# Rescheduling the pipeline's first slots and last group: half-width Q/K projection units, tail softmax work moved to VectorE, and keep-warm matmuls

A Trainium2 kernel in raw Bass, reviewed for correctness before it was run.

## The reference

~~~python
import numpy as np
import jax
import jax.numpy as jnp
def _softmax(x, axis=-1):
    return jax.nn.softmax(x, axis=axis)
def _gelu(x):
    return jax.nn.gelu(x, approximate=True)
def _silu(x):
    return jax.nn.silu(x)
def _sigmoid(x):
    return jax.nn.sigmoid(x)
def _layernorm(x, axis=-1, eps=1e-05):
    m = jnp.mean(x, axis=axis, keepdims=True)
    v = jnp.var(x, axis=axis, keepdims=True)
    return (x - m) / jnp.sqrt(v + eps)
def _scatter_add(tgt, idx, src, axis=0):
    return tgt.at[idx].add(src)
def _segment_sum(src, seg, n):
    return jax.ops.segment_sum(src, seg, n)
kernel_name = 'mk_adj_resnorm_d1_adj_r2_c26ffe'
def setup_inputs(seed: int=0):
    np.random.seed(seed)
    _w = jnp.asarray
    def _rec_inputs():
        import jax
        import jax.numpy as jnp
        _gk = jax.random.key(seed)
        x = 7.22e-05 + 1 * jax.random.normal(jax.random.fold_in(_gk, 1), (128, 64, 512), jnp.float32)
        _a = jax.random.bernoulli(jax.random.fold_in(_gk, 2), 0.125, (128, 64, 64))
        _a = jnp.logical_or(_a, jnp.eye(64, dtype=bool))
        adj = _a.astype(jnp.int32)
        return (x, adj)
    x, adj = _rec_inputs()
    def _L0_gnn_setup():
        import jax, jax.numpy as jnp
        import numpy as np
        import math
        D_MODEL = 512
        N_HEADS = 16
        D_HEAD = D_MODEL // N_HEADS
        B, S = (4, 1024)
        key = jax.random.key(seed)
        ks = jax.random.split(key, 10)
        x = jax.random.normal(ks[0], (B, S, D_MODEL), dtype=jnp.float32)
        mask = jax.random.randint(ks[1], (B, S, S), 0, 2, dtype=jnp.int32)
        eye = jnp.eye(S, dtype=jnp.int32)[None]
        mask = jnp.maximum(mask, eye)
        std = 1.0 / math.sqrt(D_MODEL)
        Wq = jax.random.normal(ks[2], (D_MODEL, D_MODEL), dtype=jnp.float32) * std
        Wk = jax.random.normal(ks[3], (D_MODEL, D_MODEL), dtype=jnp.float32) * std
        Wv = jax.random.normal(ks[4], (D_MODEL, D_MODEL), dtype=jnp.float32) * std
        Wo = jax.random.normal(ks[5], (D_MODEL, D_MODEL), dtype=jnp.float32) * std
        bq = jnp.zeros((D_MODEL,), dtype=jnp.float32)
        bk = jnp.zeros((D_MODEL,), dtype=jnp.float32)
        bv = jnp.zeros((D_MODEL,), dtype=jnp.float32)
        bo = jnp.zeros((D_MODEL,), dtype=jnp.float32)
        return {'x': x, 'mask': mask, 'Wq': Wq, 'bq': bq, 'Wk': Wk, 'bk': bk, 'Wv': Wv, 'bv': bv, 'Wo': Wo, 'bo': bo}
    _L0_gnn_all = _L0_gnn_setup()
    _L0_gnn_in = {k: v for k, v in _L0_gnn_all.items() if k in ('Wq', 'bq', 'Wk', 'bk', 'Wv', 'bv', 'Wo', 'bo')}
    del _L0_gnn_all
    return {'x': x, 'adj': adj, 'L0_gnn_Wq': _L0_gnn_in['Wq'], 'L0_gnn_bq': _L0_gnn_in['bq'], 'L0_gnn_Wk': _L0_gnn_in['Wk'], 'L0_gnn_bk': _L0_gnn_in['bk'], 'L0_gnn_Wv': _L0_gnn_in['Wv'], 'L0_gnn_bv': _L0_gnn_in['bv'], 'L0_gnn_Wo': _L0_gnn_in['Wo'], 'L0_gnn_bo': _L0_gnn_in['bo']}
def reference(x, adj, L0_gnn_Wq, L0_gnn_bq, L0_gnn_Wk, L0_gnn_bk, L0_gnn_Wv, L0_gnn_bv, L0_gnn_Wo, L0_gnn_bo):
    import jax
    import jax.numpy as jnp
    def _L0_gnn_ref(x, mask, Wq, bq, Wk, bk, Wv, bv, Wo, bo):
        import jax, jax.numpy as jnp
        import numpy as np
        import math
        D_MODEL = 512
        N_HEADS = 16
        D_HEAD = D_MODEL // N_HEADS
        B, S = (4, 1024)
        b, s, _ = x.shape
        scale = 1.0 / math.sqrt(D_HEAD)
        def heads(t):
            return t.reshape(b, s, N_HEADS, D_HEAD).transpose(0, 2, 1, 3)
        q = heads(x @ Wq + bq)
        k = heads(x @ Wk + bk)
        v = heads(x @ Wv + bv)
        scores = jnp.einsum('bhqd,bhkd->bhqk', q, k) * scale
        scores = jnp.where(mask[:, None] == 0, -jnp.inf, scores)
        attn = jax.nn.softmax(scores, axis=-1)
        out = jnp.einsum('bhqk,bhkd->bhqd', attn, v)
        out = out.transpose(0, 2, 1, 3).reshape(b, s, D_MODEL)
        return out @ Wo + bo
    x = _layernorm(x + _L0_gnn_ref(x, adj, L0_gnn_Wq, L0_gnn_bq, L0_gnn_Wk, L0_gnn_bk, L0_gnn_Wv, L0_gnn_bv, L0_gnn_Wo, L0_gnn_bo), axis=-1)
    return x
_drawn_inputs = setup_inputs
def setup_inputs(seed=0):
    import zlib
    import numpy as np
    out = dict(_drawn_inputs(seed))
    spreads = {'L0_gnn_bq': (0.0, 0.1),
     'L0_gnn_bk': (0.0, 0.1),
     'L0_gnn_bv': (0.0, 0.1),
     'L0_gnn_bo': (0.0, 0.1)}
    factors = {}
    for name, (base, spread) in spreads.items():
        noise = np.random.default_rng([zlib.crc32(name.encode()), seed]).standard_normal(out[name].shape)
        drawn = base * np.exp(spread * noise) if base else spread * noise
        out[name] = jnp.asarray(drawn.astype(out[name].dtype))
    for name, factor in factors.items():
        out[name] = (out[name] * factor).astype(out[name].dtype)
    return out
~~~

## The kernel before

This version passed the check below.

~~~python
from contextlib import ExitStack
import concourse.bass as bass
from concourse import mybir
F32 = mybir.dt.float32
F32R = mybir.dt.float32r
I32 = mybir.dt.int32
ALU = mybir.AluOpType
ACT = mybir.ActivationFunctionType
AX_X = mybir.AxisListType.X
P = 128
GRAPHS, NODES, D = 128, 64, 512
HEADS = 16
DH = D // HEADS
KC = D // P
HC = P // DH
SQ = 32
TILES = GRAPHS * NODES // P
GT = 4
GROUPS = TILES // GT
SCALE = float(DH) ** -0.5
EPS = 1e-5
MASKED = -3.0e38
DMA = 16
LOOP = 2 * GT
START = [("k", 0), ("q", 2), ("k", 1), ("q", 3), ("k", 2), ("k", 3)]
WARM_UP = 9
def wait_for(eng, sem, count):
    if not isinstance(count, int) or count > 0:
        eng.wait_ge(sem, count)
def attention_kernel(nc, xt_dram, x_dram, adj_dram, w_dram, b_dram, out_dram):
    ctx = ExitStack()
    with ctx:
        def sb(name, shape, dt=F32):
            return ctx.enter_context(nc.sbuf_tensor(name, shape, dt))
        def sem(name):
            return ctx.enter_context(nc.semaphore(name))
        w_hi = [sb(f"w{n}_hi", [P, KC, D], F32R) for n in "qkvo"]
        w_lo = [sb(f"w{n}_lo", [P, KC, D], F32R) for n in "qkvo"]
        x_raw = sb("x_raw", [P, 2, KC, D])
        x_hi = sb("x_hi", [P, 2, KC, D], F32R)
        x_lo = sb("x_lo", [P, 2, KC, D], F32R)
        qt = sb("qt", [P, 2, KC, D])
        kt = sb("kt", [P, 2, KC, D])
        v = sb("v", [P, 2, D])
        row = sb("row", [P, 4, D])
        soft = sb("soft", [P, 2, HEADS * NODES])
        pt = sb("pt", [P, HEADS, NODES])
        ot_hi = sb("ot_hi", [P, KC, P], F32R)
        ot_lo = sb("ot_lo", [P, KC, P], F32R)
        adj = sb("adj", [P, 2, GT, NODES], I32)
        bias = sb("bias", [P, 2, GT, NODES])
        bq = sb("bq", [P, KC])
        bk = sb("bk", [P, KC])
        bv = sb("bv", [P, D])
        bo = sb("bo", [P, D])
        top = sb("top", [P, 2, HEADS])
        total = sb("total", [P, 2, HEADS])
        inverse = sb("inverse", [P, 2, HEADS])
        stats = sb("stats", [P, 2, 6])
        moments = sb("moments", [P, 2, 2])
        shifted = sb("shifted", [P, 2, 1])
        rstd = sb("rstd", [P, 2, 1])
        eps = sb("eps", [P, 1])
        minus_half = sb("minus_half", [P, 1])
        psum_s = ctx.enter_context(nc.psum_tensor("psum_s", [P, 4, D], F32))
        psum_o = ctx.enter_context(nc.psum_tensor("psum_o", [P, 2, D], F32))
        psum_v = ctx.enter_context(nc.psum_tensor("psum_v", [P, D], F32))
        psum_k = ctx.enter_context(nc.psum_tensor("psum_k", [P, D], F32))
        psum_y, psum_q = psum_o[:, 0], psum_o[:, 1]
        wq_in = [sem(f"wq_in{n}") for n in range(KC)]
        wk_in = [sem(f"wk_in{n}") for n in range(KC)]
        x0_in = [sem(f"x0_in{n}") for n in range(KC)]
        w_in = {2: sem("wv_in"), 3: sem("wo_in")}
        b_in = sem("b_in")
        x_in = [sem("x_in0"), sem("x_in1")]
        adj_in = [sem("adj_in0"), sem("adj_in1")]
        row_in = [sem(f"row_in{n}") for n in range(4)]
        stored = [sem(f"stored{n}") for n in range(4)]
        w_hi_done = sem("w_hi_done")
        w_lo_done = sem("w_lo_done")
        const_done, warm_done = sem("const_done"), sem("warm_done")
        x_hi_done = sem("x_hi_done")
        x_lo_done = sem("x_lo_done")
        q_proj, k_proj = sem("q_proj"), sem("k_proj")
        q_done, k_done = sem("q_done"), sem("k_done")
        bias_done = sem("bias_done")
        v_proj, v_done = sem("v_proj"), sem("v_done")
        scored = sem("scored")
        masked = sem("masked")
        topped = sem("topped")
        centred = sem("centred")
        exped = sem("exped")
        summed = sem("summed")
        inverted = sem("inverted")
        normed = sem("normed")
        squares_done = sem("squares_done")
        pt_done = sem("pt_done")
        mixed = sem("mixed")
        ot_hi_done = sem("ot_hi_done")
        ot_lo_done = sem("ot_lo_done")
        y_proj = sem("y_proj")
        row_biased = sem("row_biased")
        row_added = sem("row_added")
        row_stats = sem("row_stats")
        row_moments = sem("row_moments")
        row_shifted = sem("row_shifted")
        row_rstd = sem("row_rstd")
        row_done = sem("row_done")
        pe_went_on, dve_went_on, pool_went_on = sem("pe_went_on"), sem("dve_went_on"), sem("pool_went_on")
        w_raw = [qt[:, 1], kt[:, 1], row[:, :, :], soft[:, :, :].rearrange("p a (c n) -> p (a c) n", n=D)]
        def by_head(ap):
            return ap.rearrange("p (h k) -> p h k", k=NODES)
        def run_slots(eng, slot, peeled):
            for c in range(GT):
                slot(0, c)
            with eng.Fori(0, (GROUPS - 1 - peeled) // 2) as i:
                for c in range(GT, GT + LOOP):
                    slot(i, c)
            for c in range(TILES - peeled * GT, TILES + 2):
                slot(0, c)
        block = ctx.enter_context(nc.Block())
        @block.sync
        def _(sp):
            def load_x(i, c):
                g, buf = 2 * i + c // GT, c // GT % 2
                sp.dma_start(x_raw[:, buf], xt_dram[g]).then_inc(x_in[buf], DMA)
            def load_adj(i, c):
                g, buf = 2 * i + c // GT, c // GT % 2
                sp.dma_start(adj[:, buf], adj_dram[g]).then_inc(adj_in[buf], DMA)
            def load_row(i, c):
                if c >= 4:
                    sp.wait_ge(stored[c % 4], DMA * (2 * i + c // 4))
                sp.dma_start(row[:, c % 4], x_dram[8 * i + c]).then_inc(row_in[c % 4], DMA)
            for kc in range(KC):
                sp.dma_start(w_raw[0][:, kc, :], w_dram[0][:, kc, :]).then_inc(wq_in[kc], DMA)
                sp.dma_start(x_raw[:, 0, kc, :], xt_dram[0, :, kc, :]).then_inc(x0_in[kc], DMA)
            for kc in range(KC):
                sp.dma_start(w_raw[1][:, kc, :], w_dram[1][:, kc, :]).then_inc(wk_in[kc], DMA)
            for dst, src in zip((bq, bk, bv, bo), b_dram):
                sp.dma_start(dst[:, :], src).then_inc(b_in, DMA)
            sp.dma_start(w_raw[2], w_dram[2]).then_inc(w_in[2], DMA)
            load_adj(0, 0)
            load_x(0, GT)
            sp.dma_start(w_raw[3], w_dram[3]).then_inc(w_in[3], DMA)
            sp.wait_ge(x_hi_done, KC)
            sp.wait_ge(x_lo_done, KC)
            load_x(0, 2 * GT)
            sp.wait_ge(w_hi_done, 3 * KC)
            sp.wait_ge(w_lo_done, 3 * KC)
            load_row(0, 0)
            def slot(i, c):
                T = 8 * i + c
                if c % GT == 0 and c < TILES - GT:
                    wait_for(sp, bias_done, 2 * i + c // GT)
                    load_adj(i, c + GT)
                if c % GT == 0 and c < TILES - 3 * GT:
                    sp.wait_ge(x_hi_done, T + 2 * GT)
                    sp.wait_ge(x_lo_done, T + 2 * GT)
                    load_x(i, c + 3 * GT)
                if c < TILES - 1:
                    load_row(i, c + 1)
                if c >= 2:
                    sp.wait_ge(row_done, T - 1)
                    sp.dma_start(out_dram[T - 2], row[:, (c - 2) % 4]).then_inc(stored[(c - 2) % 4], DMA)
            run_slots(sp, slot, 3)
            for n in range(4):
                sp.wait_ge(stored[n], DMA * TILES // 4)
        @block.tensor
        def _(pe):
            def split_matmul(out, kc, left_hi, left_lo, right_hi, right_lo):
                nc.tensor.matmul(out, left_hi, right_hi, start=kc == 0, stop=False)
                nc.tensor.matmul(out, left_hi, right_lo, start=False, stop=False)
                return nc.tensor.matmul(out, left_lo, right_hi, start=False, stop=kc == KC - 1)
            def project_v(i, c, kc):
                T, buf, at = 8 * i + c, c // GT % 2, slice(c % GT * P, (c % GT + 1) * P)
                if kc == 0:
                    if c == 0:
                        pe.wait_ge(k_done, KC)
                        pe.wait_ge(w_hi_done, 3 * KC)
                        pe.wait_ge(w_lo_done, 3 * KC)
                    wait_for(pe, v_done, T)
                last = split_matmul(psum_v[:, :], kc, x_hi[:, buf, kc, at], x_lo[:, buf, kc, at],
                                    w_hi[2][:, kc, :], w_lo[2][:, kc, :])
                if kc == KC - 1:
                    last.then_inc(v_proj, 1)
            def project_q_chunk(i, c, kc, bank):
                buf, m = c // GT % 2, slice(c % GT * P, (c % GT + 1) * P)
                return split_matmul(bank, kc, w_hi[0][:, kc, m], w_lo[0][:, kc, m],
                                    x_hi[:, buf, kc, :], x_lo[:, buf, kc, :])
            def project_q(i, c):
                J = 8 * i + c
                if c < 2 * GT:
                    pe.wait_ge(q_done, c)
                if c % GT == 0:
                    pe.wait_ge(x_hi_done, J + GT)
                    pe.wait_ge(x_lo_done, J + GT)
                for kc in range(KC):
                    last = project_q_chunk(i, c, kc, psum_q)
                last.then_inc(q_proj, 1)
            def project_k(i, c, bank=psum_k[:, :]):
                J, buf, m = 8 * i + c, c // GT % 2, slice(c % GT * P, (c % GT + 1) * P)
                wait_for(pe, k_done, J)
                if c % GT == 0 and c > 0:
                    pe.wait_ge(x_hi_done, J + GT)
                    pe.wait_ge(x_lo_done, J + GT)
                for kc in range(KC):
                    if c == 0:
                        pe.wait_ge(w_hi_done, KC + kc + 1)
                        pe.wait_ge(w_lo_done, KC + kc + 1)
                    last = split_matmul(bank, kc, w_hi[1][:, kc, m], w_lo[1][:, kc, m],
                                        x_hi[:, buf, kc, :], x_lo[:, buf, kc, :])
                last.then_inc(k_proj, 1)
            def score(i, c, kc):
                T, buf, t = 8 * i + c, c // GT % 2, c % GT
                if t == 0:
                    pe.wait_ge(q_done, T + kc + 1)
                    pe.wait_ge(k_done, T + kc + 1)
                if kc == 0:
                    wait_for(pe, masked, T)
                for graph in range(2):
                    rows = slice(t * P + graph * NODES, t * P + (graph + 1) * NODES)
                    for r in range(HC):
                        f = slice(r * DH, (r + 1) * DH)
                        last = nc.tensor.matmul(
                            psum_s[graph * NODES:(graph + 1) * NODES, r, kc * NODES:(kc + 1) * NODES],
                            qt[f, buf, kc, rows], kt[f, buf, kc, rows], start=True, stop=True)
                if kc == KC - 1:
                    last.then_inc(scored, 1)
            def mix(i, c):
                T = 8 * i + c
                pe.wait_ge(pt_done, T + 1)
                pe.wait_ge(v_done, T + 1)
                wait_for(pe, row_added, T)
                pe.wait_ge(q_done, min(T + GT + 1, TILES) if isinstance(i, int) else T + GT + 1)
                pe.sem_inc(pe_went_on, 1)
                for kc in range(KC):
                    for r in range(HC):
                        h = kc * HC + r
                        for graph in range(2):
                            keys = slice(graph * NODES, (graph + 1) * NODES)
                            last = nc.tensor.matmul(
                                psum_o[r * DH:(r + 1) * DH, graph, kc * NODES:(kc + 1) * NODES],
                                v[keys, c % 2, h * DH:(h + 1) * DH], pt[keys, r * KC + kc, :],
                                start=True, stop=True)
                last.then_inc(mixed, 1)
            def project_out(i, c):
                T = 8 * i + c
                pe.wait_ge(ot_hi_done, T + 1)
                pe.wait_ge(ot_lo_done, T + 1)
                if c == 0:
                    pe.wait_ge(w_hi_done, 4 * KC)
                    pe.wait_ge(w_lo_done, 4 * KC)
                for kc in range(KC):
                    last = split_matmul(psum_y, kc, ot_hi[:, kc, :], ot_lo[:, kc, :],
                                        w_hi[3][:, kc, :], w_lo[3][:, kc, :])
                last.then_inc(y_proj, 1)
            def slot(i, c):
                if c < TILES:
                    score(i, c, 0)
                    score(i, c, 1)
                    score(i, c, 2)
                    project_v(i, c, 0)
                    project_v(i, c, 1)
                    score(i, c, 3)
                if 2 <= c <= TILES:
                    mix(i, c - 1)
                if c < TILES:
                    project_v(i, c, 2)
                    project_v(i, c, 3)
                if c < TILES - GT:
                    project_k(i, c + GT)
                if c == 1:
                    mix(i, 0)
                if 1 <= c <= TILES:
                    project_out(i, c - 1)
                if c < TILES - GT:
                    project_q(i, c + GT)
            pe.wait_ge(warm_done, 1)
            for _ in range(WARM_UP):
                nc.tensor.matmul(psum_v[:, :], w_hi[3][:, 0, 0:P], w_hi[3][:, 0, :], start=True, stop=True)
            for kc in range(KC):
                pe.wait_ge(w_hi_done, kc + 1)
                pe.wait_ge(w_lo_done, kc + 1)
                pe.wait_ge(x_hi_done, kc + 1)
                pe.wait_ge(x_lo_done, kc + 1)
                first = project_q_chunk(0, 0, kc, psum_q)
                second = project_q_chunk(0, 1, kc, psum_y)
            first.then_inc(q_proj, 1)
            second.then_inc(q_proj, 1)
            for project, c in START:
                if project == "q":
                    project_q(0, c)
                elif c < 3:
                    project_k(0, c)
                else:
                    project_k(0, c, psum_v[:, :])
            run_slots(pe, slot, 1)
        @block.scalar
        def _(act):
            def split_x(i, c):
                buf, t = c // GT % 2, c % GT
                if t == 0:
                    act.wait_ge(x_in[buf], DMA * (i + c // GT // 2 + (1 if buf else 0)))
                    if c >= 2 * GT:
                        act.wait_ge(q_proj, 8 * i + c - GT)
                if c >= 2 * GT:
                    act.wait_ge(v_proj, 8 * i + c - 2 * GT + 1)
                rows = slice(t * P, (t + 1) * P)
                nc.scalar.copy(x_hi[:, buf, :, rows], x_raw[:, buf, :, rows]).then_inc(x_hi_done, 1)
            def read_q(i, c, bank=psum_q):
                J, buf, m = 8 * i + c, c // GT % 2, c % GT
                act.wait_ge(q_proj, J + 1)
                if c >= 2 * GT:
                    act.wait_ge(scored, J - m - GT)
                nc.scalar.activation(qt[:, buf, m, :], bank, ACT.Identity,
                                     bias=bq[:, m:m + 1], scale=1.0).then_inc(q_done, 1)
            def read_k(i, c, bank=psum_k[:, :]):
                J, buf, m = 8 * i + c, c // GT % 2, c % GT
                act.wait_ge(k_proj, J + 1)
                if c >= 2 * GT:
                    act.wait_ge(scored, J - m - GT)
                nc.scalar.activation(kt[:, buf, m, :], bank, ACT.Identity,
                                     bias=bk[:, m:m + 1], scale=1.0).then_inc(k_done, 1)
            def exp(i, c):
                T = 8 * i + c
                act.wait_ge(centred, T + 1)
                nc.scalar.activation(soft[:, c % 2, :], soft[:, c % 2, :], ACT.Exp,
                                     scale=SCALE).then_inc(exped, 1)
            def read_ot(i, c):
                T = 8 * i + c
                act.wait_ge(mixed, T + 1)
                wait_for(act, y_proj, T)
                nc.scalar.copy(ot_hi[:, :, :].rearrange("p c (b q) -> p b c q", b=2),
                               psum_o[:, :, 0:KC * NODES].rearrange("p b (c q) -> p b c q", q=NODES)
                               ).then_inc(ot_hi_done, 1)
            def slot(i, c):
                if 1 <= c <= TILES:
                    read_ot(i, c - 1)
                if c < TILES - 2 * GT:
                    split_x(i, c + 2 * GT)
                if c < TILES:
                    exp(i, c)
                if c < TILES - GT:
                    read_k(i, c + GT)
                    read_q(i, c + GT)
            def split_w(n, kc):
                if n == 0:
                    act.wait_ge(wq_in[kc], DMA)
                elif n == 1:
                    act.wait_ge(wk_in[kc], DMA)
                elif kc == 0:
                    act.wait_ge(w_in[n], DMA)
                nc.scalar.copy(w_hi[n][:, kc, :], w_raw[n][:, kc, :]).then_inc(w_hi_done, 1)
            for kc in range(KC):
                split_w(0, kc)
                act.wait_ge(x0_in[kc], DMA)
                nc.scalar.copy(x_hi[:, 0, kc, :], x_raw[:, 0, kc, :]).then_inc(x_hi_done, 1)
            for kc in range(KC):
                split_w(1, kc)
            act.wait_ge(b_in, DMA * 4)
            read_q(0, 0)
            read_q(0, 1, psum_y)
            for n, (project, c) in enumerate(START):
                if project == "q":
                    read_q(0, c)
                elif c < 3:
                    read_k(0, c)
                else:
                    read_k(0, c, psum_v[:, :])
                for part in (n % 2 * 2, n % 2 * 2 + 1):
                    if n < 2:
                        split_w(2, part)
                    elif n < 4:
                        split_x(0, GT + part)
                    else:
                        split_w(3, part)
            run_slots(act, slot, 3)
        @block.vector
        def _(dve):
            def split_x(i, c):
                buf, rows = c // GT % 2, slice(c % GT * P, (c % GT + 1) * P)
                dve.wait_ge(x_hi_done, 8 * i + c + 1)
                nc.vector.tensor_tensor(x_lo[:, buf, :, rows], x_raw[:, buf, :, rows],
                                        x_hi[:, buf, :, rows].bitcast(F32), ALU.subtract).then_inc(x_lo_done, 1)
            def read_v(i, c):
                T = 8 * i + c
                dve.wait_ge(v_proj, T + 1)
                wait_for(dve, mixed, T - 1)
                nc.vector.tensor_tensor(v[:, c % 2, :], psum_v[:, :], bv[:, :], ALU.add).then_inc(v_done, 1)
            def mask(i, c):
                T = 8 * i + c
                if c % GT == 0:
                    dve.wait_ge(bias_done, 2 * i + c // GT + 1)
                dve.wait_ge(scored, T + 1)
                wait_for(dve, pt_done, T - 1)
                nc.vector.tensor_tensor(
                    soft[:, c % 2, :].rearrange("p (r c k) -> p r c k", r=HC, k=NODES),
                    psum_s[:, :, 0:KC * NODES].rearrange("p r (c k) -> p r c k", k=NODES),
                    bias[:, c // GT % 2, c % GT, :].unsqueeze(1).unsqueeze(1).to_broadcast([P, HC, KC, NODES]),
                    ALU.add).then_inc(masked, 1)
                dve.wait_ge(masked, T + 1)
                nc.vector.tensor_reduce(top[:, c % 2, :], by_head(soft[:, c % 2, :]), AX_X,
                                        ALU.max).then_inc(topped, 1)
            def transpose(i, c):
                T = 8 * i + c
                dve.wait_ge(normed, T + 1)
                wait_for(dve, mixed, T)
                nc.vector.transpose(pt[:, :, :].rearrange("p h q -> p (h q)"),
                                    soft[:, c % 2, :]).then_inc(squares_done, 1)
                dve.wait_ge(squares_done, T + 1)
                for q0 in range(0, P, SQ):
                    half = q0 // SQ % 2
                    k0 = q0 + SQ * (1 - 2 * half)
                    keys = slice((1 - half) * SQ, (2 - half) * SQ)
                    queries = slice(half * SQ, (half + 1) * SQ)
                    last = nc.vector.transpose(pt[k0:k0 + SQ, :, queries],
                                               by_head(soft[q0:q0 + SQ, c % 2, :])[:, :, keys])
                last.then_inc(pt_done, 1)
            def sum_up(i, c):
                T = 8 * i + c
                dve.wait_ge(exped, T + 1)
                nc.vector.tensor_reduce(total[:, c % 2, :], by_head(soft[:, c % 2, :]), AX_X,
                                        ALU.add).then_inc(summed, 1)
                dve.wait_ge(summed, T + 1)
                nc.vector.reciprocal(inverse[:, c % 2, :], total[:, c % 2, :]).then_inc(inverted, 1)
            def split_ot(i, c):
                T = 8 * i + c
                dve.wait_ge(ot_hi_done, T + 1)
                wait_for(dve, y_proj, T)
                nc.vector.tensor_tensor(
                    ot_lo[:, :, :].rearrange("p c (b q) -> p b c q", b=2),
                    psum_o[:, :, 0:KC * NODES].rearrange("p b (c q) -> p b c q", q=NODES),
                    ot_hi[:, :, :].rearrange("p c (b q) -> p b c q", b=2).bitcast(F32),
                    ALU.subtract).then_inc(ot_lo_done, 1)
            def add_row(i, c):
                T = 8 * i + c
                dve.wait_ge(y_proj, T + 1)
                dve.wait_ge(row_biased, T + 1)
                nc.vector.tensor_tensor(row[:, c % 4, :], psum_y, row[:, c % 4, :],
                                        ALU.add).then_inc(row_added, 1)
                dve.wait_ge(row_added, T + 1)
                nc.vector.bn_stats(stats[:, c % 2, :], row[:, c % 4, :]).then_inc(row_stats, 1)
                dve.wait_ge(row_stats, T + 1)
                dve.sem_inc(dve_went_on, 1)
                nc.vector.bn_aggr(moments[:, c % 2, :], stats[:, c % 2, :]).then_inc(row_moments, 1)
            def norm_row(i, c):
                T = 8 * i + c
                dve.wait_ge(row_rstd, T + 1)
                nc.vector.tensor_scalar(row[:, c % 4, :], row[:, c % 4, :], moments[:, c % 2, 0:1],
                                        rstd[:, c % 2, :], ALU.subtract, ALU.mult).then_inc(row_done, 1)
            def slot(i, c):
                if c < TILES:
                    mask(i, c)
                if 1 <= c <= TILES:
                    split_ot(i, c - 1)
                if c < TILES:
                    read_v(i, c)
                if c >= 2:
                    norm_row(i, c - 2)
                if c < TILES - 2 * GT:
                    split_x(i, c + 2 * GT)
                if c < TILES:
                    sum_up(i, c)
                if 1 <= c <= TILES:
                    add_row(i, c - 1)
                if c < TILES:
                    transpose(i, c)
            def split_w(n, kc):
                dve.wait_ge(w_hi_done, n * KC + kc + 1)
                nc.vector.tensor_tensor(w_lo[n][:, kc, :], w_raw[n][:, kc, :],
                                        w_hi[n][:, kc, :].bitcast(F32), ALU.subtract).then_inc(w_lo_done, 1)
            nc.vector.memset(w_hi[3][:, 0, :].bitcast(F32), 0.0).then_inc(warm_done, 1)
            for kc in range(KC):
                split_w(0, kc)
                dve.wait_ge(x_hi_done, kc + 1)
                nc.vector.tensor_tensor(x_lo[:, 0, kc, :], x_raw[:, 0, kc, :],
                                        x_hi[:, 0, kc, :].bitcast(F32), ALU.subtract).then_inc(x_lo_done, 1)
            for n in (1, 2):
                for kc in range(KC):
                    split_w(n, kc)
            dve.wait_ge(b_in, DMA * 4)
            for c in range(GT, 2 * GT):
                split_x(0, c)
            for kc in range(KC):
                split_w(3, kc)
            dve.wait_ge(w_lo_done, 4 * KC)
            run_slots(dve, slot, 3)
        @block.gpsimd
        def _(pool):
            def make_bias(i, c):
                g, buf = 2 * i + c // GT, c // GT % 2
                pool.wait_ge(adj_in[buf], DMA * (i + c // GT // 2 + 1))
                if c >= 2 * GT:
                    pool.wait_ge(masked, 4 * g - GT)
                pool.sem_inc(pool_went_on, 1)
                nc.gpsimd.tensor_scalar(bias[:, buf], adj[:, buf], 0.0, MASKED, ALU.is_equal,
                                        ALU.mult).then_inc(bias_done, 1)
            def add_bo(i, c):
                T = 8 * i + c
                pool.wait_ge(row_in[c % 4], DMA * (2 * i + c // 4 + 1))
                nc.gpsimd.tensor_tensor(row[:, c % 4, :], row[:, c % 4, :], bo[:, :],
                                        ALU.add).then_inc(row_biased, 1)
            def centre(i, c):
                T = 8 * i + c
                pool.wait_ge(topped, T + 1)
                nc.gpsimd.tensor_tensor(by_head(soft[:, c % 2, :]), by_head(soft[:, c % 2, :]),
                                        top[:, c % 2, :].unsqueeze(2).to_broadcast([P, HEADS, NODES]),
                                        ALU.subtract).then_inc(centred, 1)
            def norm(i, c):
                T = 8 * i + c
                pool.wait_ge(inverted, T + 1)
                nc.gpsimd.tensor_tensor(by_head(soft[:, c % 2, :]), by_head(soft[:, c % 2, :]),
                                        inverse[:, c % 2, :].unsqueeze(2).to_broadcast([P, HEADS, NODES]),
                                        ALU.mult).then_inc(normed, 1)
            def make_rstd(i, c):
                T = 8 * i + c
                pool.wait_ge(row_moments, T + 1)
                nc.gpsimd.tensor_tensor(shifted[:, c % 2, :], moments[:, c % 2, 1:2], eps[:, :],
                                        ALU.add).then_inc(row_shifted, 1)
                pool.wait_ge(row_shifted, T + 1)
                nc.gpsimd.tensor_tensor(rstd[:, c % 2, :], shifted[:, c % 2, :], minus_half[:, :],
                                        ALU.pow).then_inc(row_rstd, 1)
            def slot(i, c):
                if c < TILES:
                    centre(i, c)
                if c % GT == 1 and c < TILES - GT:
                    make_bias(i, c + GT)
                if c < TILES:
                    norm(i, c)
                if 1 <= c <= TILES:
                    make_rstd(i, c - 1)
                if c < TILES:
                    add_bo(i, c)
            nc.gpsimd.memset(eps[:, :], EPS)
            nc.gpsimd.memset(minus_half[:, :], -0.5).then_inc(const_done, 1)
            pool.wait_ge(const_done, 1)
            make_bias(0, 0)
            pool.wait_ge(b_in, DMA * 4)
            run_slots(pool, slot, 1)
_SHAPES = {"xt": (GROUPS, P, KC, D), "x": (TILES, P, D), "adj": (GROUPS, P, GT, NODES)}
def kernel(x, adj, L0_gnn_Wq, L0_gnn_bq, L0_gnn_Wk, L0_gnn_bk, L0_gnn_Wv, L0_gnn_bv, L0_gnn_Wo, L0_gnn_bo):
    import numpy as np
    import concourse.bacc as bacc
    from concourse.bass_utils import run_bass_kernel_spmd
    x, adj = np.asarray(x), np.asarray(adj)
    rows = x.reshape(TILES, P, D)
    arrays = {
        "xt": np.ascontiguousarray(x.reshape(GROUPS, GT * P, KC, P).transpose(0, 3, 2, 1)),
        "x": np.ascontiguousarray(rows),
        "adj": np.ascontiguousarray(adj.reshape(GROUPS, GT, P, NODES).transpose(0, 2, 1, 3)),
    }
    for name, w in zip("qkvo", (L0_gnn_Wq, L0_gnn_Wk, L0_gnn_Wv, L0_gnn_Wo)):
        arrays["w" + name] = np.ascontiguousarray(np.asarray(w).reshape(KC, P, D).transpose(1, 0, 2))
    for name, b in zip("qkvo", (L0_gnn_bq, L0_gnn_bk, L0_gnn_bv, L0_gnn_bo)):
        b = np.asarray(b)
        arrays["b" + name] = np.ascontiguousarray(b.reshape(KC, P).T if name in "qk" else b.reshape(1, D))
    arrays = {f"in_{n}": a for n, a in arrays.items()}
    nc = bacc.Bacc("TRN2", target_bir_lowering=False, num_devices=1)
    dram = {n: nc.dram_tensor(n, a.shape, mybir.dt.from_np(a.dtype), kind="ExternalInput").ap()
            for n, a in arrays.items()}
    out = nc.dram_tensor("out_rows", (TILES, P, D), F32, kind="ExternalOutput").ap()
    by_feature = [dram[f"in_b{n}"] for n in "qk"]
    on_all_rows = [dram[f"in_b{n}"].to_broadcast([P, D]) for n in "vo"]
    attention_kernel(nc, dram["in_xt"], dram["in_x"], dram["in_adj"], [dram[f"in_w{n}"] for n in "qkvo"],
                     by_feature + on_all_rows, out)
    result = run_bass_kernel_spmd(nc, [arrays], core_ids=[0])
    return result.results[0]["out_rows"].reshape(GRAPHS, NODES, D)
~~~

## The change

The change shortens the start and the drain of a hand-scheduled attention kernel. The last group's Q and K projections are cut into eight half-width units spread over slots 56 to 61, and the last tile's centring and normalising move from GpSimd to VectorE. Dummy matmuls keep the TensorE clock up while it waits at the end. In slot 1 the Q projection is pulled ahead of the first `mix` to fill idle TensorE time, and waits judged redundant are dropped.

~~~diff
--- before.py
+++ after.py
@@ -22,9 +22,11 @@
 MASKED = -3.0e38
 DMA = 16
 LOOP = 2 * GT
 START = [("k", 0), ("q", 2), ("k", 1), ("q", 3), ("k", 2), ("k", 3)]
-WARM_UP = 9
+LAST = TILES - GT
+UNITS = {LAST - 4: (0, 1), LAST - 3: (2,), LAST - 2: (3,), LAST - 1: (4, 5), LAST: (6,), LAST + 1: (7,)}
+WARM_START, WARM_PT, WARM_OT = 9, 18, 5
 def wait_for(eng, sem, count):
     if not isinstance(count, int) or count > 0:
         eng.wait_ge(sem, count)
 def attention_kernel(nc, xt_dram, x_dram, adj_dram, w_dram, b_dram, out_dram):
@@ -117,8 +119,18 @@
                 for c in range(GT, GT + LOOP):
                     slot(i, c)
             for c in range(TILES - peeled * GT, TILES + 2):
                 slot(0, c)
+        def centre(eng, ops, i, c):
+            eng.wait_ge(topped, 8 * i + c + 1)
+            ops.tensor_tensor(by_head(soft[:, c % 2, :]), by_head(soft[:, c % 2, :]),
+                              top[:, c % 2, :].unsqueeze(2).to_broadcast([P, HEADS, NODES]),
+                              ALU.subtract).then_inc(centred, 1)
+        def norm(eng, ops, i, c):
+            eng.wait_ge(inverted, 8 * i + c + 1)
+            ops.tensor_tensor(by_head(soft[:, c % 2, :]), by_head(soft[:, c % 2, :]),
+                              inverse[:, c % 2, :].unsqueeze(2).to_broadcast([P, HEADS, NODES]),
+                              ALU.mult).then_inc(normed, 1)
         block = ctx.enter_context(nc.Block())
         @block.sync
         def _(sp):
             def load_x(i, c):
@@ -187,20 +199,17 @@
                 buf, m = c // GT % 2, slice(c % GT * P, (c % GT + 1) * P)
                 return split_matmul(bank, kc, w_hi[0][:, kc, m], w_lo[0][:, kc, m],
                                     x_hi[:, buf, kc, :], x_lo[:, buf, kc, :])
             def project_q(i, c):
-                J = 8 * i + c
                 if c < 2 * GT:
                     pe.wait_ge(q_done, c)
-                if c % GT == 0:
-                    pe.wait_ge(x_hi_done, J + GT)
-                    pe.wait_ge(x_lo_done, J + GT)
                 for kc in range(KC):
                     last = project_q_chunk(i, c, kc, psum_q)
                 last.then_inc(q_proj, 1)
             def project_k(i, c, bank=psum_k[:, :]):
                 J, buf, m = 8 * i + c, c // GT % 2, slice(c % GT * P, (c % GT + 1) * P)
-                wait_for(pe, k_done, J)
+                if c != 3:
+                    wait_for(pe, k_done, J)
                 if c % GT == 0 and c > 0:
                     pe.wait_ge(x_hi_done, J + GT)
                     pe.wait_ge(x_lo_done, J + GT)
                 for kc in range(KC):
@@ -209,13 +218,28 @@
                         pe.wait_ge(w_lo_done, KC + kc + 1)
                     last = split_matmul(bank, kc, w_hi[1][:, kc, m], w_lo[1][:, kc, m],
                                         x_hi[:, buf, kc, :], x_lo[:, buf, kc, :])
                 last.then_inc(k_proj, 1)
+            def project_unit(n):
+                buf, half, w, proj = LAST // GT % 2, n // 4 * 2 * P, 1 - n % 2, (k_proj, q_proj)[n % 2]
+                if n == 0:
+                    pe.wait_ge(x_hi_done, TILES)
+                    pe.wait_ge(x_lo_done, TILES)
+                pe.wait_ge((q_done, k_done)[n % 2], LAST + (n + 1) // 2)
+                for m in (n // 2 % 2 * 2, n // 2 % 2 * 2 + 1):
+                    for kc in range(KC):
+                        last = split_matmul(psum_k[:, m % 2 * 2 * P:(m % 2 + 1) * 2 * P], kc,
+                                            w_hi[w][:, kc, m * P:(m + 1) * P], w_lo[w][:, kc, m * P:(m + 1) * P],
+                                            x_hi[:, buf, kc, half:half + 2 * P], x_lo[:, buf, kc, half:half + 2 * P])
+                last.then_inc(proj, 1)
             def score(i, c, kc):
                 T, buf, t = 8 * i + c, c // GT % 2, c % GT
-                if t == 0:
+                if t == 0 and c < LAST:
                     pe.wait_ge(q_done, T + kc + 1)
                     pe.wait_ge(k_done, T + kc + 1)
+                elif t % 2 == 0 and c >= LAST:
+                    pe.wait_ge(q_done, LAST + t + kc // 2 + 1)
+                    pe.wait_ge(k_done, LAST + t + kc // 2 + 1)
                 if kc == 0:
                     wait_for(pe, masked, T)
                 for graph in range(2):
                     rows = slice(t * P + graph * NODES, t * P + (graph + 1) * NODES)
@@ -230,9 +254,10 @@
                 T = 8 * i + c
                 pe.wait_ge(pt_done, T + 1)
                 pe.wait_ge(v_done, T + 1)
                 wait_for(pe, row_added, T)
-                pe.wait_ge(q_done, min(T + GT + 1, TILES) if isinstance(i, int) else T + GT + 1)
+                if c < LAST - GT:
+                    pe.wait_ge(q_done, T + GT + 1)
                 pe.sem_inc(pe_went_on, 1)
                 for kc in range(KC):
                     for r in range(HC):
                         h = kc * HC + r
@@ -261,24 +286,37 @@
                     score(i, c, 2)
                     project_v(i, c, 0)
                     project_v(i, c, 1)
                     score(i, c, 3)
-                if 2 <= c <= TILES:
+                if c == 1:
+                    project_q(0, 1 + GT)
+                elif 2 <= c <= TILES:
+                    if c == TILES:
+                        pe.wait_ge(v_done, TILES)
+                        keep_warm(WARM_PT)
                     mix(i, c - 1)
                 if c < TILES:
                     project_v(i, c, 2)
                     project_v(i, c, 3)
-                if c < TILES - GT:
+                if c == 1:
+                    mix(0, 0)
+                if c < LAST - GT:
                     project_k(i, c + GT)
-                if c == 1:
-                    mix(i, 0)
+                elif c in UNITS:
+                    project_unit(UNITS[c][0])
+                elif c == TILES:
+                    keep_warm(WARM_OT)
                 if 1 <= c <= TILES:
                     project_out(i, c - 1)
-                if c < TILES - GT:
+                if c < LAST - GT and c != 1:
                     project_q(i, c + GT)
+                elif c in UNITS and len(UNITS[c]) > 1:
+                    project_unit(UNITS[c][1])
+            def keep_warm(count):
+                for _ in range(count):
+                    nc.tensor.matmul(psum_v[:, :], w_hi[3][:, 0, 0:P], w_hi[3][:, 0, :], start=True, stop=True)
             pe.wait_ge(warm_done, 1)
-            for _ in range(WARM_UP):
-                nc.tensor.matmul(psum_v[:, :], w_hi[3][:, 0, 0:P], w_hi[3][:, 0, :], start=True, stop=True)
+            keep_warm(WARM_START)
             for kc in range(KC):
                 pe.wait_ge(w_hi_done, kc + 1)
                 pe.wait_ge(w_lo_done, kc + 1)
                 pe.wait_ge(x_hi_done, kc + 1)
@@ -293,9 +331,9 @@
                 elif c < 3:
                     project_k(0, c)
                 else:
                     project_k(0, c, psum_v[:, :])
-            run_slots(pe, slot, 1)
+            run_slots(pe, slot, 3)
         @block.scalar
         def _(act):
             def split_x(i, c):
                 buf, t = c // GT % 2, c % GT
@@ -320,8 +358,18 @@
                 if c >= 2 * GT:
                     act.wait_ge(scored, J - m - GT)
                 nc.scalar.activation(kt[:, buf, m, :], bank, ACT.Identity,
                                      bias=bk[:, m:m + 1], scale=1.0).then_inc(k_done, 1)
+            def read_unit(n):
+                buf, half = LAST // GT % 2, n // 4 * 2 * P
+                to, b, proj, done = ((kt, bk, k_proj, k_done), (qt, bq, q_proj, q_done))[n % 2]
+                act.wait_ge(proj, LAST + n // 2 + 1)
+                act.wait_ge(scored, LAST - GT)
+                for m in (n // 2 % 2 * 2, n // 2 % 2 * 2 + 1):
+                    last = nc.scalar.activation(
+                        to[:, buf, m, half:half + 2 * P], psum_k[:, m % 2 * 2 * P:(m % 2 + 1) * 2 * P],
+                        ACT.Identity, bias=b[:, m:m + 1], scale=1.0)
+                last.then_inc(done, 1)
             def exp(i, c):
                 T = 8 * i + c
                 act.wait_ge(centred, T + 1)
                 nc.scalar.activation(soft[:, c % 2, :], soft[:, c % 2, :], ACT.Exp,
@@ -339,11 +387,17 @@
                 if c < TILES - 2 * GT:
                     split_x(i, c + 2 * GT)
                 if c < TILES:
                     exp(i, c)
-                if c < TILES - GT:
+                if c == 1:
+                    read_q(0, 1 + GT)
+                    read_k(0, 1 + GT)
+                elif c < LAST - GT:
                     read_k(i, c + GT)
                     read_q(i, c + GT)
+                elif c in UNITS:
+                    for n in UNITS[c]:
+                        read_unit(n)
             def split_w(n, kc):
                 if n == 0:
                     act.wait_ge(wq_in[kc], DMA)
                 elif n == 1:
@@ -450,8 +504,10 @@
                                         rstd[:, c % 2, :], ALU.subtract, ALU.mult).then_inc(row_done, 1)
             def slot(i, c):
                 if c < TILES:
                     mask(i, c)
+                if c == TILES - 1:
+                    centre(dve, nc.vector, i, c)
                 if 1 <= c <= TILES:
                     split_ot(i, c - 1)
                 if c < TILES:
                     read_v(i, c)
@@ -460,11 +516,15 @@
                 if c < TILES - 2 * GT:
                     split_x(i, c + 2 * GT)
                 if c < TILES:
                     sum_up(i, c)
+                if c == TILES - 1:
+                    norm(dve, nc.vector, i, c)
+                if LAST <= c < TILES:
+                    transpose(i, c)
                 if 1 <= c <= TILES:
                     add_row(i, c - 1)
-                if c < TILES:
+                if c < LAST:
                     transpose(i, c)
             def split_w(n, kc):
                 dve.wait_ge(w_hi_done, n * KC + kc + 1)
                 nc.vector.tensor_tensor(w_lo[n][:, kc, :], w_raw[n][:, kc, :],
@@ -499,20 +559,8 @@
                 T = 8 * i + c
                 pool.wait_ge(row_in[c % 4], DMA * (2 * i + c // 4 + 1))
                 nc.gpsimd.tensor_tensor(row[:, c % 4, :], row[:, c % 4, :], bo[:, :],
                                         ALU.add).then_inc(row_biased, 1)
-            def centre(i, c):
-                T = 8 * i + c
-                pool.wait_ge(topped, T + 1)
-                nc.gpsimd.tensor_tensor(by_head(soft[:, c % 2, :]), by_head(soft[:, c % 2, :]),
-                                        top[:, c % 2, :].unsqueeze(2).to_broadcast([P, HEADS, NODES]),
-                                        ALU.subtract).then_inc(centred, 1)
-            def norm(i, c):
-                T = 8 * i + c
-                pool.wait_ge(inverted, T + 1)
-                nc.gpsimd.tensor_tensor(by_head(soft[:, c % 2, :]), by_head(soft[:, c % 2, :]),
-                                        inverse[:, c % 2, :].unsqueeze(2).to_broadcast([P, HEADS, NODES]),
-                                        ALU.mult).then_inc(normed, 1)
             def make_rstd(i, c):
                 T = 8 * i + c
                 pool.wait_ge(row_moments, T + 1)
                 nc.gpsimd.tensor_tensor(shifted[:, c % 2, :], moments[:, c % 2, 1:2], eps[:, :],
@@ -520,14 +568,14 @@
                 pool.wait_ge(row_shifted, T + 1)
                 nc.gpsimd.tensor_tensor(rstd[:, c % 2, :], shifted[:, c % 2, :], minus_half[:, :],
                                         ALU.pow).then_inc(row_rstd, 1)
             def slot(i, c):
-                if c < TILES:
-                    centre(i, c)
+                if c < TILES - 1:
+                    centre(pool, nc.gpsimd, i, c)
                 if c % GT == 1 and c < TILES - GT:
                     make_bias(i, c + GT)
-                if c < TILES:
-                    norm(i, c)
+                if c < TILES - 1:
+                    norm(pool, nc.gpsimd, i, c)
                 if 1 <= c <= TILES:
                     make_rstd(i, c - 1)
                 if c < TILES:
                     add_bo(i, c)
~~~

## The check

The check is the build for the chip, then a run in the instruction-level simulator with its race detector on. The run must end, and the outputs must be finite and agree with the reference within bounds. The ways it can end:

A. it passes
B. a data race: two accesses to the same memory (SBUF, PSUM or DRAM) that nothing orders, a PSUM bank conflict among them
C. a semaphore race: a wait that different increments can meet, or an increment or clear that is not ordered with a wait and can change what the wait sees
D. deadlock or hang: instructions wait on each other for ever, whether the build finds the cycle, the simulator stops, or the run times out
E. NaN or inf turns up in an output or on the way
F. wrong values: finite, but they differ from the reference by more than the check allows
G. a read of memory that was never written or still holds another tile's data, or an access out of bounds
H. the build refuses the kernel: no space, an operand or instruction that the hardware rules do not allow, or a check of the builder such as low-precision accumulation
I. the chip stops the program with an error

## The review, before the run

Constants: TILES = 64, GT = 4, LAST = 60. Units 0 to 7 run in slots 56 to 61.

**Last-group units (safe).**
- `q_done` and `k_done` each get 60 increments from `read_q`/`read_k` and 4 from `read_unit`, so 64 as before.
- `LAST + (n+1)//2` makes unit n wait for the read of unit n-1: k_done 61 for n=1, q_done 61 for n=2, and so on to k_done 64 for n=7.
- Unit 0 waits q_done 60. ScalarE issues `read_k(59)` before `read_q(59)`, so `psum_k` is free.
- The second chunk's `start` clears only written-bits of the bank. The first chunk is complete by then, and `psum_s` already relies on this.
- `score` at t=0 waits 61 then 62, and at t=2 waits 63 then 64. These match the halves and chunks it reads.
- `scored >= 56` frees buffer 1 of `qt`/`kt`. `x_hi_done`/`x_lo_done` >= 64 cover all of group 15.

**Two-engine semaphores (safe).**
- `centred` and `normed` take 63 increments from GpSimd and one from VectorE.
- VectorE reaches `centre(63)` only after `sum_up(62)`, which needs `exp(62)`, which needs GpSimd's 63rd `centred`.
- `norm(63)` follows `transpose(62)`, which waits normed 63.

**Tail (safe).**
- `transpose` ahead of `add_row` closes no cycle: `norm(c)` on GpSimd precedes `make_rstd(c-1)`.
- `keep_warm(WARM_PT)` waits v_done 64 before overwriting `psum_v`, which nobody reads again.

**Dropped waits (safe).**
- `project_k` of the same group start always precedes `project_q`, so its x waits cover both.
- `project_k(0, 3)` writes `psum_v`, which only warm-up matmuls have touched.
- From tile 56 on, `mix` needs no q_done wait, because `mix(55)` waited 60 and the units use `psum_k`.

**Slot 1: least trust.** `psum_q` is `psum_o[:, 1]`, and `mix` writes columns 0:256 of both `psum_o` banks on all partitions.
- TensorE now issues `project_q(0, 1 + GT)`, filling `psum_q` with Q chunk 1 of group 1. Then come `project_v`, then `mix(0, 0)`. Previously `project_q(0, 5)` came after `mix` and `project_out(0)`.
- `mix(0, 0)` waits `pe.wait_ge(q_done, T + GT + 1)`, which is 5. The count is 4 from the start-up and 1 from `read_q(0, 4)`. The read of chunk 5 is the sixth, so this wait does not cover it.
- No other wait covers it. ScalarE's slot 1 begins with `read_ot(i, c - 1)`, whose `act.wait_ge(mixed, T + 1)` needs `mix(0, 0)` finished. `read_q(0, 1 + GT)` comes after that and after `exp`.

So `mix(0, 0)` always overwrites columns 0:256 of the unread Q projection with graph 1's attention output for tile 0. `read_q(0, 5)` then copies that, plus `bq`, into `qt[:, 1, 1, 0:256]`. Those are the queries of heads 4 to 7 for tiles 4 and 5, 256 tokens in all. Raising the wait to 6 alone would deadlock, because ScalarE would still be stuck in `read_ot(0)`.

The values are finite and plausible. True Q entries are about 1 in size; attention outputs are a few tenths. A quarter of the heads in 256 rows get wrong softmax weights, which shifts those output rows by roughly 0.1 to 0.2. That is far beyond the accuracy the hi/lo split aims for.

**Would the race detector stop it first?** Both writes to `psum_q` are on TensorE in program order, and the read is ordered after both through `mixed` and `q_proj`. `mix(0, 1)` waits q_done 6. No read/write pair is unordered.

One unordered pair is new: `split_ot(0)` on VectorE and `read_q(0, 5)` on ScalarE both read the `psum_q` bank. The Trainium skill's PSUM page counts read against read as a collision on the chip. A detector built on conflicting writes would not report it. In time, `read_q` also waits behind `exp(1)` and GpSimd's `centre(1)`, so overlap is unlikely.

No hang in slot 1: every wait there can be met. Shapes, operand types and closures build as before.

Chances: A 4, B 17, C 3, D 2, E 1, F 70, G 1, H 1, I 1.

Forecast: F

## The result

The version failed with a data race.

~~~text
PsumBankConflict: PSUM bank conflict (core 0): Activation READ(psum_o) and the earlier DVE READ(psum_o) both use PSUM bank 5, partitions 0-31, and nothing orders them: the earlier instruction is DVE instruction #39 and engine Activation is only synchronized with DVE instructions through #38. Two engines may not access one 2048-byte PSUM bank within the same 32-partition quadrant at the same time, reads included and whether or not their bytes overlap (here partitions 0-127 on DVE and 0-127 on Activation): the bank is one single-ported RAM per partition and the hardware does not arbitrate. On trn2 the NEFF runs to completion and NRT reports TRAINIUM_NC_ERROR_TYPE_PSUM_COLLISION (NRT_EXEC_COMPLETED_WITH_ERR, code 1004), a colliding read can return corrupted data and a colliding Activation or DVE write is mostly dropped; measured for every pairing of a PE write, an Activation read or write and a DVE read or write in one block, clean across quadrants and across banks. Order the two with a semaphore wait, or put them on different banks. (neuron-cc's scheduler fences such pairs, in a pass concourse does not run; Tile serializes the accesses to each PSUM bank.)
Prior Instruction I-3947 : DVE TensorTensor wait:S[ot_hi_done]>=1 out=[dt.float32r@ot_lo_set:[[512, 128], [64, 2], [128, 4], [1, 64]]] in=[dt.float32@psum_o_set:[[1024, 128], [512, 2], [1, 256]], dt.float32@ot_hi_set:[[512, 128], [64, 2], [128, 4], [1, 64]]] op=AluOpType.subtract  update:S[ot_lo_done]++1
Current Instruction I-3566 : ACT Activation wait:S[q_proj]>=6 out=[dt.float32@qt_set+2560:[[4096, 128], [1, 512]]] in=[dt.float32@psum_o_set+512:[[1024, 128], [1, 512]], dt.float32@bq_set+1:[[4, 128], [1, 1]], 1, 0] func=ActivationFunctionType.Identity  update:S[q_done]++1
~~~

## The repair

A later version passed the same check. Against the failing version:

~~~diff
--- before.py
+++ after.py
@@ -255,7 +255,9 @@
                 pe.wait_ge(pt_done, T + 1)
                 pe.wait_ge(v_done, T + 1)
                 wait_for(pe, row_added, T)
-                if c < LAST - GT:
+                if c == 0:
+                    pe.wait_ge(q_done, GT + 2)
+                elif c < LAST - GT:
                     pe.wait_ge(q_done, T + GT + 1)
                 pe.sem_inc(pe_went_on, 1)
                 for kc in range(KC):
@@ -382,18 +384,18 @@
                                psum_o[:, :, 0:KC * NODES].rearrange("p b (c q) -> p b c q", q=NODES)
                                ).then_inc(ot_hi_done, 1)
             def slot(i, c):
+                if c == 1:
+                    read_q(0, 1 + GT)
                 if 1 <= c <= TILES:
                     read_ot(i, c - 1)
                 if c < TILES - 2 * GT:
                     split_x(i, c + 2 * GT)
                 if c < TILES:
                     exp(i, c)
-                if c == 1:
-                    read_q(0, 1 + GT)
-                    read_k(0, 1 + GT)
-                elif c < LAST - GT:
+                if c < LAST - GT:
                     read_k(i, c + GT)
-                    read_q(i, c + GT)
+                    if c != 1:
+                        read_q(i, c + GT)
                 elif c in UNITS:
                     for n in UNITS[c]:
                         read_unit(n)
~~~

## Which parts matter

Each of these was run through the same check:

- only the part of the repair at lines 258 to 258 (from `if c < LAST - GT:`) of the failing version: deadlocked ("DeadlockException: Deadlock detected! / simulate(): machine quiescent with 27 timeline(s) still parked — deadlock: /   core 0 I-3560: parked on SemWait { wait: SyncWait { sync_type: semaphore, id: 150, ant_name: Some("mixed"), wait_mode: sem_ge_imm, wait_value: Some(1), wait_reg: None }, receive_overhead_ns: 8 }")
- only the part of the repair at lines 385 to 385 (from `if 1 <= c <= TILES:`) of the failing version: failed with a data race ("PsumBankConflict: PSUM bank conflict (core 0): PE WRITE(psum_o) and the earlier Activation READ(psum_o) both use PSUM bank 5, partitions 0-31, and nothing orders them: the earlier instruction is Activation instruction #37 and engine PE is only synchronized with Activation instructions through #36. Two engines may not access one 2048-byte PSUM bank within the same 32-partition quadrant at the same time, reads included and whether or not their bytes overlap (here partitions 0-127 on Activation and 0-31 on PE): the bank is one single-ported RAM per partitio")
- only the part of the repair at lines 391 to 396 (from `if c == 1:`) of the failing version: deadlocked ("DeadlockException: Deadlock detected! / simulate(): machine quiescent with 14 timeline(s) still parked — deadlock: /   core 0 I-3568: parked on SemWait { wait: SyncWait { sync_type: semaphore, id: 150, ant_name: Some("mixed"), wait_mode: sem_ge_imm, wait_value: Some(2), wait_reg: None }, receive_overhead_ns: 4 }")
- the repair without its part at lines 258 to 258 (from `if c < LAST - GT:`) of the failing version: failed with a data race ("PsumBankConflict: PSUM bank conflict (core 0): PE WRITE(psum_o) and the earlier Activation READ(psum_o) both use PSUM bank 5, partitions 0-31, and nothing orders them: the earlier instruction is Activation instruction #37 and engine PE is only synchronized with Activation instructions through #36. Two engines may not access one 2048-byte PSUM bank within the same 32-partition quadrant at the same time, reads included and whether or not their bytes overlap (here partitions 0-127 on Activation and 0-31 on PE): the bank is one single-ported RAM per partitio")
- the repair without its part at lines 385 to 385 (from `if 1 <= c <= TILES:`) of the failing version: deadlocked ("DeadlockException: Deadlock detected! / simulate(): machine quiescent with 26 timeline(s) still parked — deadlock: /   core 0 I-3560: parked on SemWait { wait: SyncWait { sync_type: semaphore, id: 150, ant_name: Some("mixed"), wait_mode: sem_ge_imm, wait_value: Some(1), wait_reg: None }, receive_overhead_ns: 8 }")
- the repair without its part at lines 391 to 396 (from `if c == 1:`) of the failing version: failed with a data race, as before

## Why

**The fault.** The change moves `project_q(0, 1 + GT)` on TensorE ahead of `mix(0, 0)` in slot 1, and leaves the matching read on ScalarE after `read_ot(0)`. Both parties use `psum_q`, which is `psum_o[:, 1]`, and `mix` writes into that same bank.

The tool's pair can be identified from its operands.
- "Current" is `read_q(0, 5)`: it waits `q_proj` >= 6, writes `qt` at offset 2560 = 2048 + 512 (buffer 1, chunk 1), and reads `psum_o` + 512.
- "Prior" is `split_ot(0)`: it waits `ot_hi_done` >= 1 and reads both banks of `psum_o`.

DVE instruction #39 can be counted.
- Start-up: one memset, 8 in the Q and x splits, 8 for `n in (1, 2)`, 4 `split_x`, 4 for `split_w(3, kc)`. That makes 25.
- Slot 0: mask 2, `read_v` 1, `split_x` 1, `sum_up` 2, transpose 5. That makes 36.
- Slot 1: `mask` gives #37 and #38, and `split_ot(0)` is #39.

#38 is the reduce that raises `topped` to 2. Through `topped` and `centred`, `exp(1)` ties ScalarE to #38 and no further, which is what the message says.

Before the change, `project_q(0, 5)` followed `project_out(0)`, which waits `pe.wait_ge(ot_lo_done, T + 1)`. So `q_proj` = 6 implied that `split_ot(0)` was done. After the move it no longer does.

**A second effect of the same move.** `mix(0, 0)` waits `q_done` >= 5: four start-up reads plus `read_q(0, 4)`. The read of chunk 5 is the sixth, and in ScalarE order it follows `read_ot(0)`, which needs `mixed` >= 1. So `mix(0, 0)` always overwrites columns 0:256 of the unread projection. This follows from the code. The run stopped at the bank conflict, so no wrong value was shown.

**The repair.** It has three parts, and the runs show that none passes alone and none can be left out.
- Line 385 reads chunk 5 before `read_ot(0)`. ScalarE's order and `ot_hi_done` then place that read before `split_ot(0)`.
- Line 258 makes `mix(0, 0)` wait `q_done` >= `GT + 2` = 6, so it cannot write the bank before that read. Without it, the tool reports PE's write against Activation #37 with PE synchronized only through #36. Counting ScalarE the same way (32 start-up, 4 in slot 0), #36 is `read_q(0, 4)` and #37 is the early `read_q(0, 5)`.
- Lines 391 to 396 remove the late read. Without this part the race remains; its full message is not printed, but by the code nothing orders the late read with `split_ot(0)`. The regrouping of `read_k` there keeps its place after `exp`.

**The partial deadlocks.**
- Line 258 alone: on TensorE, the `q_done` wait stands before `mix(0, 0)`'s matmuls and its `mixed` increment. On ScalarE, `read_ot(0)` stands before the sixth `read_q`. TensorE waits for that read, and ScalarE waits for `mixed` >= 1.
- Lines 391 to 396 alone: `read_q(0, 5)` is issued nowhere. On TensorE, `mix(0, 1)` needs `q_done` 6 before it can raise `mixed`. On ScalarE, `read_ot(1)` stands before `read_q(0, 6)`, and it parks on `mixed` >= 2.
- The repair without line 385 lacks the read too, so `mix(0, 0)` waits for a sixth increment that cannot arrive, and ScalarE parks on `mixed` >= 1.

**Cure or silencing.** This is a cure: the projection is read before it is overwritten, and the check finds no unordered pair on the bank. The units for the last group, the tail moves and the keep-warm matmuls have no part in it; they stay unchanged in the passing version. Not settled: how large the wrong values would have been, and whether they would have exceeded the check's bounds.

## On a chip

By the code, the overwritten Q columns would harm the result on a chip at any timing, because the read always follows `mix(0, 0)`. The reported pair would also do harm if the two reads met in time: the Trainium skill's PSUM page records a ScalarE read and a VectorE read of one bank and quadrant as a collision, with status 1004 and mostly wrong data. Whether they would overlap in time here is not shown.

## The review in hindsight

The review found the cause, chose another letter, and even named the exact pair the tool reported: `split_ot(0)` and `read_q(0, 5)` both reading the `psum_q` bank with nothing between them.

The step that went wrong is "A detector built on conflicting writes would not report it." Nothing supported that assumption. The Trainium skill's PSUM page, which the review cites in the same paragraph, counts reads against reads by bank and quadrant, and the chip itself does not keep the engines apart.

The next step, "so overlap is unlikely", answered a question of order with an estimate of time. `exp(1)` and `centre(1)` lead back only to `topped` = 2. On VectorE that increment comes from `mask(1)`, which stands before `split_ot(0)` in `slot`. So the chain orders nothing about `split_ot(0)`, and this could be read off without a run.

The overwrite analysis is sound by the code, though no failing run got as far as showing a wrong value. "Raising the wait to 6 alone would deadlock" was confirmed by the run of that part.

## What to carry to other kernels

When an instruction that fills a shared PSUM bank is moved earlier, list every engine's access to that bank, reads included, and find for each pair the semaphore that orders them. A completion count also carries whatever its producer had waited for, so moving the producer ahead of a wait silently drops that ordering for every consumer that relied on it. Check whether the consumer has to move in the same change, and whether the guard on the next writer counts the moved read; here raising the guard without moving the read deadlocked, and moving the read without raising the guard left a race.
